# A change to a kernel

A Trainium2 kernel in raw Bass. Each change is traced through the code before it is run; then its result is given, and at the end why.

## The kernel

This version passes the check below. Parts that the changes do not touch are left out, as marked.

~~~python
from contextlib import ExitStack
import numpy as np
import concourse.bass as bass
from concourse import mybir
F32 = mybir.dt.float32
F32R = mybir.dt.float32r
ALU = mybir.AluOpType
ACT = mybir.ActivationFunctionType
AX_X = mybir.AxisListType.X
P = 128
BATCH, SEQ, DM = 2, 1024, 256
TOKENS = BATCH * SEQ
CT = 512
KC = DM // P
SHARED, EXPERTS, EXPERT_H, TOP_K = 512, 8, 128, 2
SU = SHARED // P
UNITS = SU + EXPERTS
def split_products(nc, out, lhs, rhs, first, last):
    for i, (x, y) in enumerate(((0, 0), (0, 1), (1, 0))):
        mm = nc.tensor.matmul(out, lhs[x], rhs[y], start=first and i == 0, stop=last and i == 2)
    return mm
def wait(eng, semaphore, value):
    if isinstance(value, int) and value <= 0:
        return
    eng.wait_ge(semaphore, value)
def moe_phase(nc, a, cond):
    with ExitStack() as ctx:
        def sb(name, shape, dtype=F32):
            return ctx.enter_context(nc.sbuf_tensor("moe_" + name, shape, dtype))
        def ps(name, shape):
            return ctx.enter_context(nc.psum_tensor("moe_" + name, shape, F32))
        def sem(name):
            return ctx.enter_context(nc.semaphore("moe_" + name))
# ... lines 34 to 62 left out
        bias = sb("bias", [P, EXPERTS])
        ident, tri = sb("ident", [P, P]), sb("tri", [P, EXPERTS, EXPERTS])
# ... lines 65 to 73 left out
        first = ps("first", [P, 3, 2, CT])
# ... lines 75 to 78 left out
        high_done, split_done = sem("high_done"), sem("split_done")
# ... lines 80 to 83 left out
        t_done, summed, comb_ready = sem("t_done"), sem("summed"), sem("comb_ready")
# ... lines 85 to 116 left out
        def _(pe):
            pe.wait_ge(loaded_router, 3 * 16)
            pe.wait_ge(wide_made, 1)
            for b in range(BATCH):
                for k in range(KC):
                    mm = nc.tensor.matmul(t_part[:, b, :], temb_wide[:, k, b, :], rout_t[:, k, :],
                                          start=(k == 0), stop=(k == KC - 1))
            mm.then_inc(t_done, 1)
            for t in range(NT):
                if t % (CT // P) == 0:
                    pe.wait_ge(loaded_x[t * P // CT], 16)
                for k in range(KC):
                    mm = nc.tensor.matmul(logits[:, t, :], xT[:, k, t * P:(t + 1) * P], rout[:, k, :],
                                          start=(k == 0), stop=(k == KC - 1))
            mm.then_inc(logits_done, 1)
            pe.wait_ge(ident_done, 1)
            def chunk(c, first_chunk=False):
                xs = [[x_s[i][:, k, bass.ds(c * CT, CT)] for i in range(2)] for k in range(KC)]
                def hidden(u):
                    if first_chunk:
                        pe.wait_ge(split_done, SW3 if u < SU else RW1)
                        if u == 1:
                            pe.wait_ge(summed, 1)
                    elif u == 0:
                        pe.wait_ge(split_done, X1 + c - 1)
# ... lines 142 to 145 left out
                    for k in range(KC):
                        mm = split_products(nc, value, [w[:, k, u * P:(u + 1) * P] for w in w1_s], xs[k], k == 0, k == KC - 1)
                    mm.then_inc(first_done, 1)
                    if u < SU:
                        for k in range(KC):
                            mm = split_products(nc, factor, [w[:, k, u * P:(u + 1) * P] for w in w3_s], xs[k],
                                                k == 0, k == KC - 1)
                    else:
                        for t in range(CT // P):
                            for i in range(2):
                                gates = comb_s[i][:, t, u - SU:u - SU + 1].to_broadcast([P, P])
                                mm = nc.tensor.matmul(factor[:, t * P:(t + 1) * P], gates, ident_s[:],
                                                      start=(i == 0), stop=(i == 1))
                    mm.then_inc(first_done, 1)
                def project(u):
                    if first_chunk:
                        pe.wait_ge(split_done, SW2 if u < SU else RW2)
                    pe.wait_ge(hid_split, UNITS * c + u + 1)
                    for cc in range(KC):
                        if u == 0:
                            wait(pe, second_read, KC * c)
                        mm = split_products(nc, second[:, cc, :], [w[:, u, cc * P:(cc + 1) * P] for w in w2_s],
                                            [h[:, u % HB, :] for h in hid_s], u == 0, u == UNITS - 1)
                        if u == UNITS - 1:
                            mm.then_inc(second_done, 1)
                        elif cc == KC - 1:
                            mm.then_inc(hid_used, 1)
# ... lines 173 to 182 left out
        def _(act):
            def high(s):
# ... lines 185 to 190 left out
                nc.scalar.activation(part(s, 0), SPLITS[s][0], ACT.Copy).then_inc(high_done, 1)
# ... lines 192 to 194 left out
            nc.scalar.activation(ident_s[:], ident[:], ACT.Copy).then_inc(ident_done, 1)
            act.wait_ge(summed, 1)
            nc.scalar.activation(prob[:], score[:], ACT.Sigmoid).then_inc(probs_done, 1)
            def high_hidden(c, u):
# ... lines 199 to 201 left out
                else:
                    wait(act, second_done, KC * c)
                nc.scalar.activation(hid_s[0][:, u % HB, :], hid[:, u % 2, :], ACT.Copy).then_inc(hid_high, 1)
            def chunk(c, first_chunk=False):
# ... lines 206 to 215 left out
                for cc in range(KC):
                    act.wait_ge(second_done, KC * c + cc + 1)
                    wait(act, stored[0][cc], 16 * c)
                    wait(act, turned_back, KC * (c - 1) + cc + 1)
                    nc.scalar.activation(out_sb[:, cc, :], second[:, cc, :], ACT.Copy,
                                         scale=1.0 / (1 + TOP_K)).then_inc(second_read, 1)
# ... lines 222 to 225 left out
        def _(pool):
            for s in range(len(SPLITS)):
                pool.wait_ge(high_done, s + 1)
                nc.gpsimd.tensor_tensor(part(s, 1), SPLITS[s][0], part(s, 0).bitcast(F32), ALU.subtract
                                        ).then_inc(split_done, 1)
        @block.vector
        def _(dve):
# ... lines 233 to 247 left out
            step.then_inc(summed, 1)
# ... lines 249 to 269 left out
            def chunk(c):
                wait(dve, first_done, 2 * UNITS * c)
                whole = comb[:, bass.ds(c * (CT // P), CT // P), :]
                nc.vector.tensor_copy(comb_s[0][:], whole).then_inc(comb_ready, 1)
# ... lines 274 to 276 left out
                def low_hidden(u):
                    dve.wait_ge(hid_high, UNITS * c + u + 1)
                    nc.vector.tensor_tensor(hid_s[1][:, u % HB, :], hid[:, u % 2, :], hid_s[0][:, u % HB, :].bitcast(F32),
                                            ALU.subtract).then_inc(hid_split, 1)
                for u in range(UNITS):
                    dve.wait_ge(first_done, 2 * (UNITS * c + u) + 2)
                    dve.wait_ge(act_done, UNITS * c + u + 1)
                    wait(dve, hid_split, UNITS * c + u - 1)
                    nc.vector.tensor_tensor(hid[:, u % 2, :], act_h[:, u % 2, :], first[:, u % 3, 1, :],
                                            ALU.mult).then_inc(hid_done, 1)
# ... lines 287 to 289 left out
                for cc in range(KC):
                    dve.wait_ge(second_read, KC * c + cc + 1)
                    wait(dve, stored[1][cc], 16 * c)
# ... lines 293 to 296 left out
DIN, NST, DTR, TAPS = 512, 16, 16, 4
DC = DIN // P
GROUPS = 2 * BATCH
HALVES = SEQ // CT
PASSES = 2
Q = DC // PASSES
RG = 4
NR = NST // RG
UB = PASSES * NST * Q
BLOCKS = GROUPS * HALVES
HCR = 12
# ... lines 308 to 327 stand in the diff
    def step(k, p):
        return [use for q in range(Q) for use in ((0, ("dt", k, p, q)), (1, ("z", k, p, q)))]
    order = feed(0)
    for k in range(BLOCKS):
# ... lines 332 to 340 left out
    for bank, use in order:
        count[bank] += 1
        uses[use] = count[bank]
    return uses
def mamba_phase(nc, a, cond, bc_rows, y_all):
    with ExitStack() as ctx:
        def sb(name, shape):
            return ctx.enter_context(nc.sbuf_tensor("scan_" + name, shape, F32))
        def ps(name, shape):
            return ctx.enter_context(nc.psum_tensor("scan_" + name, shape, F32))
        def sem(name):
            return ctx.enter_context(nc.semaphore("scan_" + name))
# ... lines 353 to 356 left out
        ident = sb("ident", [P, P])
# ... lines 358 to 393 left out
        def _(sp):
# ... lines 395 to 405 left out
            def rows(k):
# ... lines 407 to 409 left out
                for r in range(RG):
                    wait(sp, dbu_done, PASSES * NST * (k - 1) + NST + NR * (r + 1))
                    wait(sp, hc_done, UB * (k - 1) + Q * (NST + NR * (r + 1)))
# ... lines 413 to 423 left out
            sp.dma_start(ident[:], a["ident"]).then_inc(ident_in, 16)
# ... lines 425 to 444 left out
        def _(pe):
            def claim(bank, *key):
                wait(pe, bank_free[bank], USES[key] - 1)
            def in_proj(k, dc):
# ... lines 449 to 452 left out
                for c in range(KC):
                    mm = nc.tensor.matmul(pb[:, dc % 2, :], inw[:, c, dc * P:(dc + 1) * P], xin[:, c, :],
                                          start=(c == 0), stop=(c == KC - 1))
                mm.then_inc(bank_ready[dc % 2], 1)
            def x_proj(k):
# ... lines 458 to 460 left out
                for dc in range(DC):
                    mm = nc.tensor.matmul(pb[0:DTR + 2 * NST, 0, :], xw[:, dc, :], uc[:, k % UCR, dc, :],
                                          start=(dc == 0), stop=(dc == DC - 1))
                mm.then_inc(bank_ready[0], 1)
            def dt_z(k, p, q):
# ... lines 466 to 472 left out
                for c in range(KC):
                    mm = nc.tensor.matmul(pb[:, 1, :], inw[:, c, DIN + dc * P:DIN + (dc + 1) * P], xin[:, c, :],
                                          start=(c == 0), stop=(c == KC - 1))
                mm.then_inc(bank_ready[1], 1)
            def out_proj(k, cc):
# ... lines 478 to 481 left out
                for dc in range(DC):
                    mm = nc.tensor.matmul(pb[:, cc, :], outw[:, dc, cc * P:(cc + 1) * P], uc[:, k % UCR, dc, :],
                                          start=(dc == 0), stop=(dc == DC - 1))
                mm.then_inc(bank_ready[cc], 1)
            def add_states(k, p, n):
                for q in range(Q):
                    s = UB * k + (p * NST + n) * Q + q
                    pe.wait_ge(hc_done, s + 1)
                    if n == 0 and q == 0:
                        wait(pe, y_read, Q * (PASSES * k + p))
# ... lines 492 to 515 left out
        def _(act):
            def conv_in(k, dc):
                v = k // HALVES % 2
                bank = dc % 2
# ... lines 520 to 522 left out
                nc.scalar.activation(uc[:, k % UCR, dc, :], pb[:, bank, :], ACT.Identity,
                                     scale=cw[:, v, dc, TAPS - 1:TAPS], bias=cb[:, v, dc]
# ... lines 525 to 533 left out
            def soft_in(k, p, q):
# ... lines 535 to 537 left out
                bias = dtb[:, k // HALVES % 2, dc]
# ... lines 539 to 552 left out
            def decay(k, p, n):
                if n == 0:
                    act.wait_ge(delta_done, Q * (PASSES * k + p + 1))
                for q in range(Q):
                    s = UB * k + (p * NST + n) * Q + q
                    wait(act, hc_done, s - HSR + 1)
                    nc.scalar.activation(hs[:, s % HSR, :], delta[:, p, q, :], ACT.Exp,
                                         scale=neg_a[:, k // HALVES % 2, Q * p + q, n:n + 1]).then_inc(da_done, 1)
# ... lines 561 to 601 left out
        def _(pool):
# ... lines 603 to 613 left out
            def inputs(k, p, n):
# ... lines 615 to 619 left out
                wait(pool, scan_done, Q * (m - DBR + 1))
                row = bc[:, n // NR, 0, n % NR, :].unsqueeze(1).to_broadcast([P, Q, CT])
                nc.gpsimd.tensor_tensor(dbu[:, m % DBR], du[:, p], row, ALU.mult).then_inc(dbu_done, 1)
# ... lines 623 to 642 left out
        def _(dve):
            def tap(k, dc, t):
# ... lines 645 to 649 left out
                nc.vector.scalar_tensor_tensor(uc[:, k % UCR, dc, :], u[:, dc, lo:lo + CT],
                                               cw[:, k // HALVES % 2, dc, t:t + 1], uc[:, k % UCR, dc, :],
                                               ALU.mult, ALU.add).then_inc(conv, 1)
            def silu(k, dc):
                dve.wait_ge(th_done, DC * k + dc + 1)
                nc.vector.scalar_tensor_tensor(uc[:, k % UCR, dc, :], th[:, dc % 2, :], 1.0, uc[:, k % UCR, dc, :],
                                               ALU.add, ALU.mult).then_inc(uc_done, 1)
            def gate_in(k, p, q):
                dve.wait_ge(thz_done, Q * (PASSES * k + p) + q + 1)
                wait(dve, yg_done, Q * (PASSES * (k - 1) + p) + q + 1)
                nc.vector.scalar_tensor_tensor(sz[:, p, q, :], thz[:, q, :], 1.0, pb[:, 1, :], ALU.add, ALU.mult
                                               ).then_inc(bank_free[1], 1)
            def skip_add(k, p, q):
                dc = Q * p + q
                dve.wait_ge(ysum_done, UB * k + (p + 1) * NST * Q - Q + q + 1)
                nc.vector.scalar_tensor_tensor(uc[:, k % UCR, dc, :], uc[:, k % UCR, dc, :],
                                               dp[:, k // HALVES % 2, dc],
                                               ysum[:, q, :], ALU.mult, ALU.add).then_inc(y_read, 1)
# ... lines 668 to 683 left out
            def weigh(k, p, n, q):
# ... lines 685 to 688 left out
                wait(dve, ysum_done, s - HCR + 1)
# ... lines 690 to 708 left out
            nc.vector.tensor_scalar(cw[:], cw[:], 0.5, None, ALU.mult).then_inc(zeroed, 1)
            nc.vector.tensor_scalar(cb[:], cb[:], 0.5, None, ALU.mult).then_inc(zeroed, 1)
            dve.wait_ge(neg_done, 1)
            dve.wait_ge(zeroed, 3)
            nc.vector.tensor_scalar(neg_a[:], neg_a[:], -1.0, None, ALU.mult).then_inc(neg_done, 1)
# ... lines 714 to 731 left out
def mamba_inputs(i):
# ... lines 733 to 735 left out
    def cols(v):
        return np.ascontiguousarray(np.moveaxis(v.reshape(DC, P, *v.shape[1:]), 0, 1))
# ... lines 738 to 745 left out
NEXP, SLOTS = 64, 32
NP = NEXP * SLOTS
NCH = NP // CT
MT = SEQ // P
JT = CT // P
# ... lines 751 to 757 stand in the diff
        def ps(name, shape):
            return ctx.enter_context(nc.psum_tensor("mix_" + name, shape, F32))
        def sem(name):
            return ctx.enter_context(nc.semaphore("mix_" + name))
        NC, CB = TOKENS // CT, SEQ // CT
        gw, pw = sb("gw", [P, 2 * KC, DM]), sb("pw", [P, KC, DM])
# ... lines 764 to 766 left out
        dif = sb("dif", [P, NC, KC, CT])
        gate, y = (sb(n, [P, 2, KC, CT]) for n in ("gate", "y"))
        mag, share = sb("mag", [P, 2, SEQ]), sb("share", [P, 2, SEQ])
        cum, ones = sb("cum", [P, SEQ]), sb("ones", [P, SEQ])
# ... lines 771 to 776 stand in the diff
        loaded_w, loaded_c = sem("loaded_w"), sem("loaded_c")
        loaded_y = [sem(f"loaded_y{c}") for c in range(NC)]
        loaded_x = [sem(f"loaded_x{b}") for b in range(BATCH)]
# ... lines 780 to 786 stand in the diff
            lo = b * SEQ + (CB - 1 - h) * CT
            return t[:, k, lo:lo + CT][:, ::-1]
        TG = MT // 2
        block = ctx.enter_context(nc.Block())
        @block.sync
        def _(sp):
            for dst, name in ((gw, "gatew"), (gb, "gateb")):
                sp.dma_start(dst[:], a[name]).then_inc(loaded_w, 16)
            for c in range(NC):
# ... lines 796 to 799 left out
                sp.dma_start(yb[:, :, b * SEQ + hb * CT:b * SEQ + (hb + 1) * CT],
                             y_all[2 * b + 1][:, :, hb * CT:(hb + 1) * CT]).then_inc(loaded_y[c], 16)
                if c == 0:
                    for dst, name in ((pw, "projw"), (prb, "projb"), (rv, "temb_T"), (kept["ident"], "ident")):
                        sp.dma_start(dst[:], a[name]).then_inc(loaded_c, 16)
                if h == 0:
                    sp.dma_start(x1[:, :, b * SEQ:(b + 1) * SEQ], a["xT"][:, :, b * SEQ:(b + 1) * SEQ]
                                 ).then_inc(loaded_x[b], 16)
            sp.dma_start(kept["phi"][:], a["phi"]).then_inc(kept["loaded_phi"], 16)
            for b in range(BATCH):
                for j in range(TG):
                    sp.wait_ge(turn_read[j % 2], b * TG + j // 2 + 1)
                    sp.dma_start(x1_rows[:, b, 2 * j:2 * j + 2, :], turn_sb[:, j % 2, :].rearrange("p (m d) -> p m d", m=2)
                                 ).then_inc(x1_stored[j % 2], 16)
            for q in range(2):
                sp.wait_ge(x1_stored[q], 16 * BATCH * TG // 2)
        @block.tensor
        def _(pe):
            def gates(c):
# ... lines 819 to 821 left out
                for cc in range(KC):
                    for k in range(2 * KC):
                        rhs = yf[:, k, c * CT:(c + 1) * CT] if k < KC else backward(yb, k - KC, c)
                        mm = nc.tensor.matmul(pg[:, c % 2, cc, :], gw[:, k, cc * P:(cc + 1) * P], rhs,
                                              start=(k == 0), stop=(k == 2 * KC - 1))
                    mm.then_inc(gate_mm, 1)
            def project(c):
                pe.wait_ge(y_done, KC * (c + 1))
                for cc in range(KC):
                    if c >= 1:
                        pe.wait_ge(res_done, KC * (c - 1) + cc + 1)
                    for k in range(KC):
                        mm = nc.tensor.matmul(pp[:, cc, :], pw[:, k, cc * P:(cc + 1) * P], y[:, c % 2, k, :],
                                              start=(k == 0), stop=(k == KC - 1))
                    mm.then_inc(proj_mm, 1)
            def turn(g):
                b, kind, j = g // (2 * TG), g // TG % 2, g % TG
                if kind == 0:
                    pe.wait_ge(res_done, KC * CB * (b + 1))
                else:
                    pe.wait_ge(xm_done, KC * (b + 1))
                if g >= 2:
                    pe.wait_ge(turn_read[g % 2], g // 2)
                for q in range(4):
                    cc, m = q % 2, 2 * j + q // 2
                    src = x1[:, cc, b * SEQ:(b + 1) * SEQ] if kind == 0 else xm_t[:, cc, b, :]
                    mm = nc.tensor.transpose(tr[:, g % 2, q * P:(q + 1) * P], src[:, m * P:(m + 1) * P], kept["ident"][:])
                mm.then_inc(turned, 1)
# ... lines 850 to 864 left out
        def _(act):
            def sigmoids(c):
                for cc in range(KC):
# ... lines 868 to 870 left out
                    nc.scalar.activation(gate[:, c % 2, cc, :], pg[:, c % 2, cc, :], ACT.Sigmoid, bias=gb[:, cc:cc + 1]
                                         ).then_inc(gate_done, 1)
            def magnitudes(b, cc):
                u = KC * b + cc
                act.wait_ge(res_done, KC * CB * (b + 1) - (KC - 1 - cc))
                wait(act, xm_done, u - 1)
                nc.scalar.activation(mag[:, cc, :], x1[:, cc, b * SEQ:(b + 1) * SEQ], ACT.Abs,
                                     accum_out=stat[:, u, 0:1]).then_inc(mag_done, 1)
            def shares(b, cc):
                u = KC * b + cc
                act.wait_ge(sum_inv, u + 1)
                nc.scalar.activation(share[:, cc, :], mag[:, cc, :], ACT.Exp, scale=stat[:, u, 2:3],
                                     accum_out=stat[:, u, 3:4]).then_inc(exp2_done, 1)
            def turned_out(g):
                b, kind, j = g // (2 * TG), g // TG % 2, g % TG
                act.wait_ge(turned, g + 1)
                if kind == 0:
                    if b or j >= 2:
# ... lines 889 to 896 stand in the diff
            for cc in range(KC):
                magnitudes(0, cc)
            for cc in range(KC):
                shares(0, cc)
            sigmoids(2)
            sigmoids(3)
            for g in range(TG):
                turned_out(g)
            for cc in range(KC):
                magnitudes(1, cc)
# ... lines 907 to 914 stand in the diff
            nc.gpsimd.memset(below[:, 0:1], 1.0).then_inc(chain, 1)
            for c in range(NC):
                for k in range(KC):
# ... lines 918 to 923 stand in the diff
            def link(ins):
                links[0] += 1
                ins.then_inc(chain, 1)
                dve.wait_ge(chain, links[0])
            def mix(c):
                for k in range(KC):
                    dve.wait_ge(gate_done, KC * c + k + 1)
                    dve.wait_ge(dif_done, KC * c + k + 1)
                    nc.vector.tensor_tensor(dif[:, c, k, :], dif[:, c, k, :], gate[:, c % 2, k, :], ALU.mult
                                            ).then_inc(mul_done, 1)
                for k in range(KC):
# ... lines 935 to 937 left out
                    nc.vector.tensor_tensor(y[:, c % 2, k, :], dif[:, c, k, :], backward(yb, k, c), ALU.add
                                            ).then_inc(y_done, 1)
            def residual(c):
                dve.wait_ge(loaded_x[c // CB], 16)
                for cc in range(KC):
                    dve.wait_ge(proj_mm, KC * c + cc + 1)
                    nc.vector.scalar_tensor_tensor(x1[:, cc, c * CT:(c + 1) * CT], pp[:, cc, :], prb[:, cc:cc + 1],
                                                   x1[:, cc, c * CT:(c + 1) * CT], ALU.add, ALU.add).then_inc(res_done, 1)
            def two_over_sum(b, cc):
# ... lines 947 to 949 left out
                nc.vector.tensor_scalar(stat[:, u, 2:3], stat[:, u, 1:2], 2.0, None, ALU.mult).then_inc(sum_inv, 1)
            def threshold(b, cc):
# ... lines 952 to 961 left out
                link(nc.vector.tensor_scalar(s[:, 6:7], below[:, SEQ:SEQ + 1], 3.0e38, s[:, 5:6], ALU.mult, ALU.add))
                nc.vector.scalar_tensor_tensor(xm_t[:, cc, b, :], mag[:, cc, :], s[:, 6:7],
                                               x1[:, cc, b * SEQ:(b + 1) * SEQ], ALU.is_ge, ALU.mult).then_inc(xm_done, 1)
# ... lines 965 to 975 left out
            residual(2)
            residual(3)
            threshold(0, 1)
            for cc in range(KC):
# ... lines 980 to 1000 stand in the diff
            return ctx.enter_context(nc.semaphore("ffn_" + name))
        et = sb("et", [P, BATCH, JT, SEQ])
# ... lines 1003 to 1010 stand in the diff
        nmax = sb("nmax", [P, NCH + 1, MT, BATCH])
        lmax = sb("lmax", [P, MT, BATCH])
        drop = sb("drop", [P, NCH, MT, BATCH])
# ... lines 1014 to 1020 stand in the diff
        oy = ps("oy", [P, CT])
# ... lines 1022 to 1028 stand in the diff
        out_done, acc_done = sem("out_done"), sem("acc_done")
        small = sem("small")
        w_loaded = [sem(f"w_loaded{j}") for j in range(JT)]
        res_loaded = [sem(f"res_loaded{j}") for j in range(2)]
        res_done = sem("res_done")
        stored = [sem(f"stored{s}") for s in range(2)]
        block = ctx.enter_context(nc.Block())
        @block.sync
        def _(sp):
            sp.dma_start(ebias[:], a["ebias"]).then_inc(loaded_b, 16)
            for j in range(JT):
                sp.dma_start(wt[:, j], a["ew"][j]).then_inc(w_loaded[j], 16)
            with sp.Fori(1, NCH) as c:
                for j in range(JT):
# ... lines 1043 to 1048 stand in the diff
                sp.dma_start(xres[:, m % 2], x1_rows[:, :, m, :]).then_inc(res_loaded[m % 2], 16)
                if m >= 1:
                    sp.wait_ge(res_done, m)
                    sp.dma_start(out[:, (m - 1) * P:m * P, :].rearrange("b p d -> p b d"), xres[:, (m - 1) % 2]
                                 ).then_inc(stored[(m - 1) % 2], 16)
            sp.wait_ge(res_done, MT)
            sp.dma_start(out[:, (MT - 1) * P:MT * P, :].rearrange("b p d -> p b d"), xres[:, (MT - 1) % 2]
# ... lines 1056 to 1059 left out
        def _(pe):
            pe.wait_ge(kept["loaded_phi"], 16)
            def logits(c, m):
                wait(pe, l_copied, BATCH * (MT * c + m))
                for b in range(BATCH):
                    for k in range(KC):
                        mm = nc.tensor.matmul(lg[:, b, :], xm_t[:, k, b, m * P:(m + 1) * P],
                                              phi[:, k, bass.ds(c * CT, CT)], start=(k == 0), stop=(k == KC - 1))
                    mm.then_inc(l_done, 1)
            def combine(c, m, last=False):
                if m == 0:
                    pe.wait_ge(y_sb, JT * (c + 1))
                elif last:
                    pe.wait_ge(acc_done, MT * c + m - 1)
                else:
                    wait(pe, acc_done, MT * c + m)
                bank = (oy, tb)[m % 2] if last else oy
                for b in range(BATCH):
                    for j in range(JT):
                        mm = nc.tensor.matmul(bank[:, b * DM:(b + 1) * DM], et[:, b, j, m * P:(m + 1) * P], y[:, j, b, :],
# ... lines 1080 to 1117 stand in the diff
                for b in range(BATCH):
                    for k in range(KC):
                        for n in range(XPT):
                            mm = nc.tensor.matmul(bank[n * SLOTS:(n + 1) * SLOTS, b * DM:(b + 1) * DM],
                                                  slots[:, b, k, j * P + n * SLOTS:j * P + (n + 1) * SLOTS],
                                                  wt[:, j, n, k, :], start=(k == 0), stop=(k == KC - 1),
                                                  tile_position=(0, n * SLOTS))
                mm.then_inc(y_mm, 1)
            def chunk(c, first):
                for m in range(MT):
                    logits(c, m)
# ... lines 1129 to 1138 stand in the diff
            for m in range(MT):
                combine(NCH - 1, m, last=True)
        @block.scalar
        def _(act):
            def turn_out(c, m):
                act.wait_ge(et_turned, 2 * (MT * c + m) + 1)
                wait(act, out_done, MT * (c - 1) + m + 1)
                nc.scalar.activation(et[:, 0, :, m * P:(m + 1) * P], tb[:].rearrange("p (j s) -> p j s", j=JT),
                                     ACT.Copy).then_inc(et_act, 1)
            def chunk(c):
                for m in range(MT):
                    t = MT * c + m
                    wait(act, diff_done, t - 1)
                    for b in range(BATCH):
# ... lines 1153 to 1160 stand in the diff
                    act.wait_ge(nm_ready, t + 1)
                    wait(act, et_turned, 2 * (t - 1))
                    for b in range(BATCH):
                        nc.scalar.activation(ex[:, m % 2, b, :], lsb[:, m % 2, b, :], ACT.Exp,
                                             bias=nmax[:, bass.ds(c + 1, 1), m, b],
                                             accum_out=part[:, bass.ds(c, 1), m, b]).then_inc(exp_done, 1)
                    nc.scalar.activation(alpha[:, bass.ds(c, 1), m, :], drop[:, bass.ds(c, 1), m, :], ACT.Exp
                                         ).then_inc(alpha_done, 1)
                turn_out(c, MT - 1)
# ... lines 1170 to 1176 stand in the diff
                chunk(c)
        @block.gpsimd
        def _(pool):
            nc.gpsimd.memset(nmax[:, 0], FAR).then_inc(init_done, 1)
            nc.gpsimd.memset(acc[:], 0.0).then_inc(init_done, 1)
        @block.vector
        def _(dve):
            links = [0]
            def link(ins):
# ... lines 1186 to 1195 stand in the diff
                dve.wait_ge(alpha_done, MT * c + m + 1)
                bank = (oy, tb)[m % 2] if last else oy
                for b in range(BATCH):
                    step = nc.vector.scalar_tensor_tensor(acc[:, m, b, :], acc[:, m, b, :], alpha[:, bass.ds(c, 1), m, b],
                                                          bank[:, b * DM:(b + 1) * DM], ALU.mult, ALU.add)
                step.then_inc(acc_done, 1)
            def chunk(c, first):
                for m in range(MT):
                    t = MT * c + m
                    dve.wait_ge(l_copied, BATCH * (t + 1))
                    nc.vector.tensor_reduce(lmax[:, m, :], lsb[:, m % 2], AX_X, ALU.max, negate=True).then_inc(small, 1)
                    dve.wait_ge(small, 2 * t + 1)
                    nc.vector.tensor_tensor(nmax[:, bass.ds(c + 1, 1), m, :].rearrange("p o b -> p (o b)"),
                                            nmax[:, bass.ds(c, 1), m, :].rearrange("p o b -> p (o b)"), lmax[:, m, :],
                                            ALU.min).then_inc(small, 1)
# ... lines 1211 to 1233 stand in the diff
                for j in range(JT):
                    dve.wait_ge(y_mm, JT * c + j + 1)
                    bank = oy if j % 2 == 0 else tb
                    nc.vector.tensor_tensor(y[:, j], bank[:].rearrange("p (b e) -> p b e", b=BATCH),
                                            ebias[:, bass.ds(c * JT + j, 1), :].to_broadcast([P, BATCH, DM]), ALU.add
# ... lines 1239 to 1241 left out
            with dve.Fori(1, NCH) as c:
                chunk(c, False)
            dve.wait_ge(alpha_done, MT * NCH)
            dve.wait_ge(exp_done, 2 * MT * NCH)
            link(nc.vector.tensor_copy(den[:], part[:, 0]))
            for c in range(1, NCH):
                link(nc.vector.tensor_tensor(den[:], den[:], alpha[:, c], ALU.mult))
                link(nc.vector.tensor_tensor(den[:], den[:], part[:, c], ALU.add))
            link(nc.vector.reciprocal(rden[:], den[:]))
            for m in range(MT):
                add_output(NCH - 1, m, last=True)
                dve.wait_ge(acc_done, MT * (NCH - 1) + m + 1)
                dve.wait_ge(res_loaded[m % 2], 16 * (m // 2 + 1))
                for b in range(BATCH):
                    last = nc.vector.scalar_tensor_tensor(xres[:, m % 2, b, :], acc[:, m, b, :], rden[:, m, b:b + 1],
# ... lines 1257 to 1270 left out
def rows(w, k=P):
    w = np.asarray(w)
    return np.ascontiguousarray(w.reshape(w.shape[0] // k, k, -1).transpose(1, 0, 2))
def moe_inputs(i):
    g = {k: np.asarray(v) for k, v in i.items()}
    return {
        "xT": rows(g["x"].reshape(TOKENS, DM).T), "temb_T": rows(g["cond_1024"].T),
# ... lines 1278 to 1280 left out
        "rw1T": rows(g["L0_cond_rw1"].transpose(2, 0, 1).reshape(DM, -1)),
        "rw2T": np.ascontiguousarray(g["L0_cond_rw2"].transpose(2, 0, 1)),
    }
def mix_and_ffn(nc, a, y_all, x1_rows, out):
    with ExitStack() as ctx:
        kept = {name: ctx.enter_context(nc.sbuf_tensor(name, shape, F32)) for name, shape in (
# ... lines 1287 to 1294 stand in the diff
        ffn_phase(nc, a, x1_rows, kept, out)
def build(nc, a, out):
    cond = nc.dram_tensor("cond", [GROUPS, P, KC, SEQ], F32).ap()
    bc_rows = nc.dram_tensor("bc_rows", [GROUPS * HALVES, 2 * NST, CT], F32).ap()
    y_all = nc.dram_tensor("y_all", [GROUPS, P, KC, SEQ], F32).ap()
    x1_rows = nc.dram_tensor("x1_rows", [P, BATCH, MT, DM], F32).ap()
# ... lines 1301 to 1303 left out
def kernel(**inputs):
# ... lines 1305 to 1309 left out
    a = {k[3:]: nc.dram_tensor(k, v.shape, F32, kind="ExternalInput").ap() for k, v in arrays.items()}
    out = nc.dram_tensor("out", [BATCH, SEQ, DM], F32, kind="ExternalOutput").ap()
# ... lines 1312 to 1314 left out
~~~

## The check

Each version is built for the chip and then run in the instruction-level simulator with its race detector on. The run must end, and the outputs must be finite and agree with the reference within bounds. A version can fail by a data race, a semaphore race, a deadlock, NaN or inf, wrong values, a read of memory that it has not written, or a refusal by the build. The simulator fills memory that was never written with NaN and refuses most reads of bytes that still belong to an earlier tile. The race detector takes semaphore waits and drains, with what follows from them, as order. Queue order serves between TensorE's matmuls and transposes, except in the row-tile case below; on another engine it does not order a compute instruction's write after an earlier compute instruction's read, whatever the distance. It also counts as data races, when nothing orders them, two engines on one PSUM bank and 32-partition quadrant, reads included; two matmuls from different row tiles of one tiling mode into one bank and quadrant; and two Pool instructions in which different Q7 cores both read or both write the same 16 partitions, the cores being counted from each operand's start partition. A wait on an engine's compute instruction covers its earlier compute instructions. Most reads of SBUF or PSUM bytes last written under another tensor's name are refused, padding included.

## Change 1, to the kernel above

~~~diff
--- before.py
+++ after.py
@@ -308,20 +308,20 @@
 HSR = 4
 DBR = 3
 UCR = 3
-IN_AT = (6, 8, 10, 12)
+IN_AT = (5, 7, 8, 11)
 OUT_AT = (13, 15)
-X_AT, DT_AT = 19, (22, 24)
-CONV_AT = (9, 11, 13, 15)
-TANH_AT = (13, 15, 17, 19)
+X_AT, DT_AT = 18, (21, 24)
+CONV_AT = (9, 11, 12, 15)
+TANH_AT = (13, 16, 17, 19)
 SCALE_AT = (17, 19)
-SOFT_AT = (2, 5)
+SOFT_AT = (3, 5)
 ROWS_AT, NEXT_SOFT_AT = 22, (25, 27)
 STEP_AT, NEXT_STEP_AT = 9, 30
 GATE_OUT_AT = 3
-TAP_AT = (20, 24, 28, 32)
-SILU_AT = (27, 31, 35, 39)
-GATE_AT, NEXT_GATE_AT = (5, 10), (49, 55)
-ADD_AT = (2, 3)
+TAP_AT = (17, 22, 26, 29)
+SILU_AT = (27, 31, 35, 37)
+GATE_AT, NEXT_GATE_AT = (5, 9), (50, 55)
+ADD_AT = (1, 2)
 def bank_uses():
     def feed(k):
         return [(dc % 2, ("u", k, dc)) for dc in range(DC)] + [(0, ("x", k))] + step(k, 0)
@@ -751,7 +751,7 @@
 XPT = P // SLOTS
 FAR = 1.0e30
 def mix_phase(nc, a, y_all, x1_rows, x1_stored, kept):
-    xm_t, xm = kept["xm_t"], kept["xm"]
+    xm_t, xm_s = kept["xm_t"], kept["xm_s"]
     with ExitStack() as ctx:
         def sb(name, shape):
             return ctx.enter_context(nc.sbuf_tensor("mix_" + name, shape, F32))
@@ -771,6 +771,8 @@
         below = sb("below", [P, SEQ + 1])
         stat = sb("stat", [P, BATCH * KC, 8])
         turn_sb = sb("turn_sb", [P, 2, CT])
+        whole = sb("whole", [P, 2, CT])
+        junk = sb("junk", [P, SEQ])
         pg = ps("pg", [P, 2, KC, CT])
         pp = ps("pp", [P, KC, CT])
         tr = ps("tr", [P, 2, CT])
@@ -780,7 +782,7 @@
         gate_mm, gate_done, dif_done, mul_done, y_done = (sem(n) for n in ("gate_mm", "gate_done", "dif_done", "mul_done", "y_done"))
         proj_mm, res_done = sem("proj_mm"), sem("res_done")
         mag_done, sum_inv, exp2_done, xm_done, chain = (sem(n) for n in ("mag_done", "sum_inv", "exp2_done", "xm_done", "chain"))
-        turned = sem("turned")
+        turned, turn_high, low_done, summed = (sem(n) for n in ("turned", "turn_high", "low_done", "summed"))
         turn_read = [sem(f"turn_read{q}") for q in range(2)]
         def backward(t, k, c):
             b, h = divmod(c, CB)
@@ -889,8 +891,18 @@
                         act.wait_ge(x1_stored[j % 2], 16 * (b * TG // 2 + j // 2))
                     nc.scalar.activation(turn_sb[:, j % 2, :], tr[:, g % 2, :], ACT.Copy).then_inc(turn_read[g % 2], 1)
                 else:
-                    nc.scalar.activation(xm[:, b, 2 * j:2 * j + 2, :], tr[:, g % 2, :].rearrange("p (m d) -> p m d", m=2),
-                                         ACT.Copy).then_inc(turn_read[g % 2], 1)
+                    high = nc.scalar.activation(xm_s[0][:, b, 2 * j:2 * j + 2, :],
+                                                tr[:, g % 2, :].rearrange("p (m d) -> p m d", m=2), ACT.Copy)
+                    if b == 0:
+                        wait(act, low_done, j - 1)
+                        nc.scalar.activation(whole[:, j % 2, :], tr[:, g % 2, :], ACT.Copy).then_inc(turn_read[g % 2], 1)
+                    else:
+                        high.then_inc(turn_high, 1)
+            def half_sums(b):
+                for cc in range(KC):
+                    wait(act, summed, KC * b + cc)
+                    nc.scalar.activation(junk[:], xm_t[:, cc, b, :], ACT.Copy, scale=0.5,
+                                         accum_out=kept["half_sum"][:, cc, b:b + 1]).then_inc(summed, 1)
             act.wait_ge(loaded_w, 2 * 16)
             sigmoids(0)
             sigmoids(1)
@@ -907,8 +919,10 @@
             for cc in range(KC):
                 shares(1, cc)
             for g in range(TG, 4 * TG):
-                if g < 3 * TG or g % 2 == 0:
-                    turned_out(g)
+                turned_out(g)
+                if g == 3 * TG - 1:
+                    half_sums(0)
+            half_sums(1)
         @block.gpsimd
         def _(pool):
             nc.gpsimd.memset(ones[:], 1.0).then_inc(chain, 1)
@@ -918,6 +932,13 @@
                     pool.wait_ge(loaded_y[c], 2 * 16)
                     nc.gpsimd.tensor_tensor(dif[:, c, k, :], yf[:, k, c * CT:(c + 1) * CT], backward(yb, k, c),
                                             ALU.subtract).then_inc(dif_done, 1)
+            for j in range(TG):
+                g = TG + j
+                pool.wait_ge(turn_read[g % 2], g // 2 + 1)
+                tile = (slice(None), 0, slice(2 * j, 2 * j + 2), slice(None))
+                nc.gpsimd.tensor_tensor(xm_s[1][tile], whole[:, j % 2, :].rearrange("p (m d) -> p m d", m=2),
+                                        xm_s[0][tile].bitcast(F32), ALU.subtract).then_inc(low_done, 1)
+            pool.wait_ge(low_done, TG)
         @block.vector
         def _(dve):
             links = [2]
@@ -980,21 +1001,22 @@
                 two_over_sum(1, cc)
             for cc in range(KC):
                 threshold(1, cc)
-            for g in range(3 * TG + 1, 4 * TG, 2):
-                b, kind, j = g // (2 * TG), g // TG % 2, g % TG
-                dve.wait_ge(turned, g + 1)
-                nc.vector.tensor_copy(xm[:, b, 2 * j:2 * j + 2, :], tr[:, g % 2, :].rearrange("p (m d) -> p m d", m=2)
-                                      ).then_inc(turn_read[g % 2], 1)
+            for j in range(TG):
+                g = 3 * TG + j
+                dve.wait_ge(turn_high, j + 1)
+                tile = (slice(None), 1, slice(2 * j, 2 * j + 2), slice(None))
+                nc.vector.tensor_tensor(xm_s[1][tile], tr[:, g % 2, :].rearrange("p (m d) -> p m d", m=2),
+                                        xm_s[0][tile].bitcast(F32), ALU.subtract).then_inc(turn_read[g % 2], 1)
 def mix_inputs(i):
     g = {k: np.asarray(v) for k, v in i.items()}
     return {"gatew": rows(g["L0_attn_gate_w"]), "projw": rows(g["L0_attn_proj_w"]),
             "gateb": np.ascontiguousarray(g["L0_attn_gate_b"].reshape(KC, P).T),
             "projb": np.ascontiguousarray(g["L0_attn_proj_b"].reshape(KC, P).T)}
 def ffn_phase(nc, a, x1_rows, kept, out):
-    xm_t, xm, phi, ident = (kept[n] for n in ("xm_t", "xm", "phi", "ident"))
+    xm_t, xm_s, half_sum, phi, ident = (kept[n] for n in ("xm_t", "xm_s", "half_sum", "phi", "ident"))
     with ExitStack() as ctx:
-        def sb(name, shape):
-            return ctx.enter_context(nc.sbuf_tensor("ffn_" + name, shape, F32))
+        def sb(name, shape, dtype=F32):
+            return ctx.enter_context(nc.sbuf_tensor("ffn_" + name, shape, dtype))
         def ps(name, shape):
             return ctx.enter_context(nc.psum_tensor("ffn_" + name, shape, F32))
         def sem(name):
@@ -1003,8 +1025,9 @@
         wt = sb("wt", [P, JT, XPT, KC, DM])
         ebias = sb("ebias", [P, NP // P, DM])
         lsb = sb("lsb", [P, 2, BATCH, CT])
-        diff, tanh = sb("diff", [P, 2, CT]), sb("tanh", [P, 2, CT])
-        disp, ex = sb("disp", [P, 2, BATCH, CT]), sb("ex", [P, 2, BATCH, CT])
+        tanh = sb("tanh", [P, 2, CT])
+        tanh_s = [sb(f"tanh_s{i}", [P, 2, CT], F32R) for i in range(2)]
+        ex = sb("ex", [P, 2, BATCH, CT])
         slots = sb("slots", [P, BATCH, KC, CT])
         y = sb("y", [P, JT, BATCH, DM])
         acc = sb("acc", [P, MT, BATCH, DM])
@@ -1014,7 +1037,7 @@
         alpha = sb("alpha", [P, NCH, MT, BATCH])
         part = sb("part", [P, NCH, MT, BATCH])
         den, rden = sb("den", [P, MT, BATCH]), sb("rden", [P, MT, BATCH])
-        xres = sb("xres", [P, 2, BATCH, DM])
+        xres = ex[:, :, :, 0:DM]
         lg = ps("lg", [P, BATCH, CT])
         sl = ps("sl", [P, BATCH, KC, CT])
         tb = ps("tb", [P, CT])
@@ -1022,7 +1045,7 @@
         loaded_b, chain = sem("loaded_b"), sem("chain")
         init_done, alpha_done = sem("init_done"), sem("alpha_done")
         l_done, l_copied, nm_ready, diff_done = sem("l_done"), sem("l_copied"), sem("nm_ready"), sem("diff_done")
-        tanh_done, disp_done, exp_done = sem("tanh_done"), sem("disp_done"), sem("exp_done")
+        tanh_done, split_done, exp_done = sem("tanh_done"), sem("split_done"), sem("exp_done")
         slots_step, sl_act, sl_dve = sem("slots_step"), sem("sl_act"), sem("sl_dve")
         et_turned, et_act, et_dve = sem("et_turned"), sem("et_act"), sem("et_dve")
         y_mm, y_sb = sem("y_mm"), sem("y_sb")
@@ -1043,6 +1066,7 @@
                     sp.wait_ge(y_mm, JT * (c - 1) + j + 1)
                     sp.dma_start(wt[:, j], a["ew"][bass.ds(c * JT + j, 1)].rearrange("o p n k e -> (o p) n k e")
                                  ).then_inc(w_loaded[j], 16)
+            sp.wait_ge(et_turned, 2 * MT * NCH)
             for m in range(MT):
                 if m >= 2:
                     sp.wait_ge(stored[m % 2], 16 * (m // 2))
@@ -1080,38 +1104,42 @@
                                               start=(j == 0), stop=(j == JT - 1))
                 mm.then_inc(out_done, 1)
             def gather(c, m, b):
-                pe.wait_ge(disp_done, 2 * (MT * c + m) + b + 1)
+                pe.wait_ge(split_done, 2 * (MT * c + m) + 2)
                 if m == 0 and b == 0:
                     wait(pe, sl_act, KC * c)
                     wait(pe, sl_dve, KC * c)
                 for cc in range(KC):
-                    mm = nc.tensor.matmul(sl[:, b, cc, :], xm[:, b, m, cc * P:(cc + 1) * P], disp[:, m % 2, b, :],
-                                          start=(m == 0), stop=(m == MT - 1))
+                    mm = split_products(nc, sl[:, b, cc, :], [x[:, b, m, cc * P:(cc + 1) * P] for x in xm_s],
+                                        [w[:, m % 2, :] for w in tanh_s], m == 0, m == MT - 1)
                 mm.then_inc(slots_step, 1)
-            def turn(c, m, b):
+            def turn(c, m, b, first):
                 pe.wait_ge(exp_done, 2 * (MT * c + m) + b + 1)
-                if b == 0:
+                bank = oy if first and b == 1 else tb
+                if first:
+                    wait(pe, (et_act, et_dve)[b], MT * c + m)
+                elif b == 0:
                     wait(pe, et_dve, MT * c + m)
                     if m == 0:
                         wait(pe, y_sb, JT * c)
                 else:
                     pe.wait_ge(et_act, MT * c + m + 1)
                 for j in range(JT):
-                    mm = nc.tensor.transpose(tb[:, j * P:(j + 1) * P], ex[:, m % 2, b, j * P:(j + 1) * P], ident[:])
+                    mm = nc.tensor.transpose(bank[:, j * P:(j + 1) * P], ex[:, m % 2, b, j * P:(j + 1) * P], ident[:])
                 mm.then_inc(et_turned, 1)
-            def tile_rest(c, m):
-                gather(c, m, 0)
-                turn(c, m, 0)
-                gather(c, m, 1)
-                turn(c, m, 1)
-            def experts(c, j):
+            def tile_rest(c, m, first):
+                for b in range(BATCH):
+                    gather(c, m, b)
+                    turn(c, m, b, first)
+            def experts(c, j, first):
                 pe.wait_ge(w_loaded[j], 16 * (c + 1))
                 if j == 0:
                     pe.wait_ge(sl_act, KC * (c + 1))
                     pe.wait_ge(sl_dve, KC * (c + 1))
                     wait(pe, acc_done, MT * c)
+                    if first:
+                        pe.wait_ge(et_dve, MT)
                 elif j == 1:
-                    pe.wait_ge(et_dve, MT * (c + 1))
+                    pe.wait_ge(et_act if first else et_dve, MT * (c + 1))
                 else:
                     pe.wait_ge(y_sb, JT * c + j - 1)
                 bank = oy if j % 2 == 0 else tb
@@ -1129,10 +1157,10 @@
                     if not first:
                         combine(c - 1, m)
                     if m >= 1:
-                        tile_rest(c, m - 1)
-                tile_rest(c, MT - 1)
+                        tile_rest(c, m - 1, first)
+                tile_rest(c, MT - 1, first)
                 for j in range(JT):
-                    experts(c, j)
+                    experts(c, j, first)
             chunk(0, True)
             with pe.Fori(1, NCH) as c:
                 chunk(c, False)
@@ -1153,8 +1181,7 @@
                         act.wait_ge(l_done, BATCH * t + b + 1)
                         nc.scalar.activation(lsb[:, m % 2, b, :], lg[:, b, :], ACT.Copy).then_inc(l_copied, 1)
                     act.wait_ge(diff_done, t + 1)
-                    wait(act, disp_done, 2 * (t - 1))
-                    nc.scalar.activation(tanh[:, m % 2, :], diff[:, m % 2, :], ACT.Tanh, scale=0.5
+                    nc.scalar.activation(tanh[:, m % 2, :], tanh[:, m % 2, :], ACT.Tanh, scale=0.5
                                          ).then_inc(tanh_done, 1)
                     if m >= 1:
                         turn_out(c, m - 1)
@@ -1170,7 +1197,8 @@
                 act.wait_ge(slots_step, 2 * MT * (c + 1) - 1)
                 wait(act, y_mm, JT * c)
                 for cc in range(KC):
-                    nc.scalar.activation(slots[:, 0, cc, :], sl[:, 0, cc, :], ACT.Copy).then_inc(sl_act, 1)
+                    nc.scalar.activation(slots[:, 0, cc, :], sl[:, 0, cc, :], ACT.Identity, scale=-0.5,
+                                         bias=half_sum[:, cc, 0:1]).then_inc(sl_act, 1)
             act.wait_ge(init_done, 1)
             chunk(0)
             with act.Fori(1, NCH) as c:
@@ -1186,10 +1214,11 @@
                 links[0] += 1
                 ins.then_inc(chain, 1)
                 dve.wait_ge(chain, links[0])
-            def turn_out(c, m):
+            def turn_out(c, m, first):
                 dve.wait_ge(et_turned, 2 * (MT * c + m) + 2)
                 wait(dve, out_done, MT * (c - 1) + m + 1)
-                nc.vector.tensor_copy(et[:, 1, :, m * P:(m + 1) * P], tb[:].rearrange("p (j s) -> p j s", j=JT)
+                bank = oy if first else tb
+                nc.vector.tensor_copy(et[:, 1, :, m * P:(m + 1) * P], bank[:].rearrange("p (j s) -> p j s", j=JT)
                                       ).then_inc(et_dve, 1)
             def add_output(c, m, last=False):
                 dve.wait_ge(out_done, MT * c + m + 1)
@@ -1211,23 +1240,25 @@
                     dve.wait_ge(small, 2 * t + 2)
                     nc.vector.tensor_tensor(drop[:, bass.ds(c, 1), m, :], nmax[:, bass.ds(c + 1, 1), m, :],
                                             nmax[:, bass.ds(c, 1), m, :], ALU.subtract).then_inc(nm_ready, 1)
-                    wait(dve, tanh_done, t - 1)
-                    nc.vector.tensor_tensor(diff[:, m % 2, :], lsb[:, m % 2, 1, :], lsb[:, m % 2, 0, :], ALU.subtract
+                    wait(dve, split_done, 2 * (t - 1))
+                    nc.vector.tensor_tensor(tanh[:, m % 2, :], lsb[:, m % 2, 1, :], lsb[:, m % 2, 0, :], ALU.subtract
                                             ).then_inc(diff_done, 1)
                     if not first:
                         add_output(c - 1, m)
                     dve.wait_ge(tanh_done, t + 1)
                     wait(dve, slots_step, 2 * (t - 1))
-                    for b, sign in enumerate((-0.5, 0.5)):
-                        nc.vector.tensor_scalar(disp[:, m % 2, b, :], tanh[:, m % 2, :], sign, 0.5, ALU.mult, ALU.add
-                                                ).then_inc(disp_done, 1)
+                    nc.vector.tensor_copy(tanh_s[0][:, m % 2, :], tanh[:, m % 2, :]).then_inc(split_done, 1)
+                    dve.wait_ge(split_done, 2 * t + 1)
+                    nc.vector.tensor_tensor(tanh_s[1][:, m % 2, :], tanh[:, m % 2, :], tanh_s[0][:, m % 2, :].bitcast(F32),
+                                            ALU.subtract).then_inc(split_done, 1)
                     if m >= 1:
-                        turn_out(c, m - 1)
+                        turn_out(c, m - 1, first)
                 dve.wait_ge(slots_step, 2 * MT * (c + 1))
                 wait(dve, y_mm, JT * c)
                 for cc in range(KC):
-                    nc.vector.tensor_copy(slots[:, 1, cc, :], sl[:, 1, cc, :]).then_inc(sl_dve, 1)
-                turn_out(c, MT - 1)
+                    nc.vector.tensor_scalar(slots[:, 1, cc, :], sl[:, 1, cc, :], 0.5, half_sum[:, cc, 1:2], ALU.mult, ALU.add
+                                            ).then_inc(sl_dve, 1)
+                turn_out(c, MT - 1, first)
                 if first:
                     dve.wait_ge(init_done, 2)
                     dve.wait_ge(loaded_b, 16)
@@ -1287,8 +1318,9 @@
             ("ident", [P, P]),
             ("phi", [P, KC, NP]),
             ("xm_t", [P, KC, BATCH, SEQ]),
-            ("xm", [P, BATCH, MT, DM]),
+            ("half_sum", [P, KC, BATCH]),
         )}
+        kept["xm_s"] = [ctx.enter_context(nc.sbuf_tensor(f"xm_s{i}", [P, BATCH, MT, DM], F32R)) for i in range(2)]
         kept["loaded_phi"] = ctx.enter_context(nc.semaphore("loaded_phi"))
         x1_stored = [ctx.enter_context(nc.semaphore(f"x1_stored{q}")) for q in range(2)]
         mix_phase(nc, a, y_all, x1_rows, x1_stored, kept)
~~~

### Trace

**Step 1. Hunks in order.**
- Scan constants: IN_AT, X_AT, DT_AT, CONV_AT, TANH_AT, SOFT_AT, TAP_AT, SILU_AT, GATE_AT, NEXT_GATE_AT, ADD_AT move by up to three slots.
- Mix names: `xm` becomes `xm_s`; `whole` and `junk` are new; semaphores `turn_high`, `low_done`, `summed` are new.
- Mix ACT: high half, `whole` copy, `half_sums`. Mix Pool: low half for b=0. Mix DVE: low half for b=1.
- FFN buffers: `diff` and `disp` go, `tanh_s` comes, `xres` becomes a slice of `ex`; `split_done` replaces `disp_done`.
- FFN SP: a wait on `et_turned` before the `xres` loads.
- FFN PE: `gather` with split products; the first chunk's b=1 transposes go to `oy`; `experts` gets new waits.
- FFN ACT and DVE: tanh in place, split, slots with `half_sum`.
- `kept`: `half_sum`, and two F32R `xm_s`.

**Step 2. Scan slots.** Could the moved slots close a cycle? PE order stays in_proj 5, 7, 8, 11, out 13, 15, x 18, dt 21, 24, the old order, so the bank claim numbers keep their sequence. ACT at slot A has issued decays up to n=A, whose `wait(act, hc_done, s - HSR + 1)` asks at most 2A-2 (A=9: s=19, 16). A DVE slot X, taken as one unit per slot, has X-1 weighs behind it if weigh lags by one.
- Tap 17 against conv 9: 16 against 16. Tap 29 against conv 15: 28 against 28.
- Silu 31 against tanh 16: 30 against 30. Silu 37 against tanh 19: 36 against 36.
- Gate 5 and 9 against soft 3 and 5: 4 against 4 and 8 against 8.

These are equalities. The old pair 25 and 49 gave 48 against 48 as well, though the loops that place the slots are left out, so the lag itself is unproved. For PE, `wait(dve, ysum_done, s - HCR + 1)` leaves DVE 11 units of lead: PE held at in_proj slot 8 for conv 9 has ysum about 16, so DVE reaches unit 26, and 16 is enough. ADD_AT 1 needs ysum 31 of the pass before, hence hc_done 31, already produced. Data order comes from counted waits, not slots. No cycle appears in the printed lines; some risk remains.

**Step 3. Mix turns, TG=4.** For g=4 (b=0, j=0) ACT writes `xm_s[0]`, then `whole[:,0]`, then turn_read[0] becomes 3. Pool waits `turn_read[g % 2], g // 2 + 1` = 3, which covers both writes. At j=2 ACT rewrites `whole[:,0]`; is Pool finished with it? `wait(act, low_done, j - 1)` asks 1, which is Pool's j=0. At j=3 it asks 2. Pool reads SBUF only, all from partition 0.

For g=12 (b=1), ACT reads bank 0 of `tr` and raises turn_high to 1. DVE waits 1, then reads the same bank and increments turn_read[0] to 7. PE's turn 14 waits 7. ACT's next read is on bank 1. Two engines share a bank only after a wait. SP's kind-0 waits keep their counts, since each g still increments exactly once.

**Step 4. half_sums.** After g=11 ACT has seen `turned` 12, and PE waited `xm_done` 2 for b=0 at g=4; after g=15 it has seen 4 the same way. The `junk` overwrite waits summed 1, 2, 3. `half_sum[:, cc, b:b + 1]` is [P,1] and all four columns are written before the FFN reads them. Copy with a scale has a precedent in the code; the Trainium skill's activation-table page says the accumulator output works the same whichever table is read.

**Step 5. Space.** In FFN bytes: et 32768, wt 32768, ebias 16384, lsb 8192, tanh 4096, tanh_s 8192, ex 8192, slots 8192, y 8192, acc 16384, together 143360. The small ones are 320+64+256·3+64·2 = 1280. Kept is 512+16384+16384+16+32768 = 66064. The total is 210704. The Trainium skill's SBUF page puts usable space at about 208 KiB, 212992, so about 2.2 KiB remain, padding of 16 bytes included. Mix comes to about 126 KiB plus 64.5 KiB, which fits. PSUM stays at eight banks in each phase.

**Step 6. tanh and split.** DVE writes the difference into `tanh[:, m % 2]` after `split_done` 2(t-1), so both splits of t-2 have read it. ACT rewrites it after `diff_done` t+1; DVE reads after `tanh_done` t+1. The removed ACT wait on `disp_done` is replaced through the DVE wait before diff. `tanh_s` is rewritten after slots_step 2(t-1), so both gathers of t-2 are done; the low half waits 2t+1. `gather` asks 2t+2. At t=2, 8 and 31 the same counts hold. F32R producers and matmul forms follow `split_products`.

**Step 7. Value.** The weight for b=0 is 0.5-0.5·tanh, so slots are half_sum-0.5·sl; ACT has `scale=-0.5`, bias column 0. DVE has 0.5·sl plus column 1. Partitions are d within cc on both sides. `Identity` takes a pointer bias, as in `conv_in`.

**Step 8. First-chunk banks.** turn b=0 writes `tb` after et_act m, b=1 writes `oy` after et_dve m. ACT reads `tb`, DVE reads `oy`. Would PE start experts over unread data? j=0 waits `et_dve, MT` before `oy`; j=1 waits et_act 8 before `tb`. In chunk 1, turn m=0 asks y_sb 4 and the combine asks y_sb 4. Both `et` halves are known complete before that combine. DVE's turn_out(7) precedes its y_mm waits, so et_dve 8 arrives without PE's experts; ACT's turn_out(7) precedes its slots wait.

**Step 9. xres in ex.** Could a load hit `ex` that is still in use? SP waits et_turned 2·8·4=64, every transpose; PE waited exp_done for each, so ACT's writes are ordered too. SP's weight loop is already over. The name is the same tensor, and the DMA fills exactly the 256 columns read later.

**Step 10. Weighing.** No fault follows from the printed lines. The riskiest new access is the DMA into `ex`, closed by `sp.wait_ge(et_turned, 2 * MT * NCH)`. The remaining doubt is a deadlock from the equal-margin scan slots, whose placing loops are unseen, and the narrow SBUF margin. The forecast is a pass.

Verdict before the run: it passes the check (chance of passing: 82 in 100).

### Result

The version passed the check.

## Why change 1 passed

A near version was refused by the build:

~~~text
ValueError: I-9611 (InstTensorTensor): ins[0], tensor 'mix_tr', is in PSUM, which the Pool engine (nc.gpsimd) cannot read or write, and the compiler refuses it. Issue this instruction on nc.vector or nc.scalar, or give it a tensor in SBUF
  line 1312, in mix_and_ffn: mix_phase(nc, a, y_all, x1_rows, x1_stored, kept)
  line 926, in mix_phase: @block.gpsimd
  line 937, in _: turned_low(nc.gpsimd, pool, g)
  line 794, in turned_low: engine.tensor_tensor(xm_s[1][tile], tr[:, g % 2, :].rearrange("p (m d) -> p m d", m=2),
~~~

From that version to this one (the hunks that bear on the fault; 11 others are left out):

~~~diff
--- before.py
+++ after.py
@@ -772,4 +772,5 @@
         stat = sb("stat", [P, BATCH * KC, 8])
         turn_sb = sb("turn_sb", [P, 2, CT])
+        whole = sb("whole", [P, 2, CT])
         junk = sb("junk", [P, SEQ])
         pg = ps("pg", [P, 2, KC, CT])
@@ -782,5 +783,5 @@
         proj_mm, res_done = sem("proj_mm"), sem("res_done")
         mag_done, sum_inv, exp2_done, xm_done, chain = (sem(n) for n in ("mag_done", "sum_inv", "exp2_done", "xm_done", "chain"))
-        turned, turn_high, summed = sem("turned"), sem("turn_high"), sem("summed")
+        turned, turn_high, low_done, summed = (sem(n) for n in ("turned", "turn_high", "low_done", "summed"))
         turn_read = [sem(f"turn_read{q}") for q in range(2)]
         def backward(t, k, c):
@@ -788,10 +789,4 @@
             lo = b * SEQ + (CB - 1 - h) * CT
             return t[:, k, lo:lo + CT][:, ::-1]
-        def turned_low(engine, eng, g):
-            b, j = g // (2 * TG), g % TG
-            eng.wait_ge(turn_high, b * TG + j + 1)
-            tile = (slice(None), b, slice(2 * j, 2 * j + 2), slice(None))
-            engine.tensor_tensor(xm_s[1][tile], tr[:, g % 2, :].rearrange("p (m d) -> p m d", m=2),
-                                 xm_s[0][tile].bitcast(F32), ALU.subtract).then_inc(turn_read[g % 2], 1)
         TG = MT // 2
         block = ctx.enter_context(nc.Block())
@@ -897,6 +892,11 @@
                     nc.scalar.activation(turn_sb[:, j % 2, :], tr[:, g % 2, :], ACT.Copy).then_inc(turn_read[g % 2], 1)
                 else:
-                    nc.scalar.activation(xm_s[0][:, b, 2 * j:2 * j + 2, :],
-                                         tr[:, g % 2, :].rearrange("p (m d) -> p m d", m=2), ACT.Copy).then_inc(turn_high, 1)
+                    high = nc.scalar.activation(xm_s[0][:, b, 2 * j:2 * j + 2, :],
+                                                tr[:, g % 2, :].rearrange("p (m d) -> p m d", m=2), ACT.Copy)
+                    if b == 0:
+                        wait(act, low_done, j - 1)
+                        nc.scalar.activation(whole[:, j % 2, :], tr[:, g % 2, :], ACT.Copy).then_inc(turn_read[g % 2], 1)
+                    else:
+                        high.then_inc(turn_high, 1)
             def half_sums(b):
                 for cc in range(KC):
@@ -933,7 +933,11 @@
                     nc.gpsimd.tensor_tensor(dif[:, c, k, :], yf[:, k, c * CT:(c + 1) * CT], backward(yb, k, c),
                                             ALU.subtract).then_inc(dif_done, 1)
-            for g in range(TG, 4 * TG):
-                if g < 2 * TG or g >= 3 * TG and g % 2 == 0:
-                    turned_low(nc.gpsimd, pool, g)
+            for j in range(TG):
+                g = TG + j
+                pool.wait_ge(turn_read[g % 2], g // 2 + 1)
+                tile = (slice(None), 0, slice(2 * j, 2 * j + 2), slice(None))
+                nc.gpsimd.tensor_tensor(xm_s[1][tile], whole[:, j % 2, :].rearrange("p (m d) -> p m d", m=2),
+                                        xm_s[0][tile].bitcast(F32), ALU.subtract).then_inc(low_done, 1)
+            pool.wait_ge(low_done, TG)
         @block.vector
         def _(dve):
@@ -998,6 +1002,10 @@
             for cc in range(KC):
                 threshold(1, cc)
-            for g in range(3 * TG + 1, 4 * TG, 2):
-                turned_low(nc.vector, dve, g)
+            for j in range(TG):
+                g = 3 * TG + j
+                dve.wait_ge(turn_high, j + 1)
+                tile = (slice(None), 1, slice(2 * j, 2 * j + 2), slice(None))
+                nc.vector.tensor_tensor(xm_s[1][tile], tr[:, g % 2, :].rearrange("p (m d) -> p m d", m=2),
+                                        xm_s[0][tile].bitcast(F32), ALU.subtract).then_inc(turn_read[g % 2], 1)
 def mix_inputs(i):
     g = {k: np.asarray(v) for k, v in i.items()}
~~~

The riskiest change is placing the new low-half subtraction for b=0 on Pool, because its input comes from the PSUM tensor `tr`. The kernel stays legal because ACT first copies the bank to SBUF: `nc.scalar.activation(whole[:, j % 2, :], tr[:, g % 2, :], ACT.Copy)`. Pool then subtracts `xm_s[0][tile].bitcast(F32)` from `whole`. Order holds as well. Pool waits `turn_read[g % 2], g // 2 + 1` (3 at g=4), which also covers ACT's earlier write of `xm_s[0]`, and `wait(act, low_done, j - 1)` guards the reuse of `whole` at j=2 and j=3. For b=1 the PSUM read sits on DVE, after `turn_high`.

The near version called `turned_low(nc.gpsimd, pool, g)`, whose `engine.tensor_tensor` read `tr[:, g % 2, :]` directly, for g=4 to 7, 12 and 14. The message names exactly that operand: "ins[0], tensor 'mix_tr', is in PSUM, which the Pool engine (nc.gpsimd) cannot read or write". The deciding rule stands in the message, and the Trainium skill's PSUM page states the same: GpSimd has no access to PSUM.

On a chip. No chip run of this version is shown, and a pass in the simulator leaves that open.

The trace in hindsight. The forecast was right. Step 3 decided it: "Pool reads SBUF only", with the counts 3, 1, 2 and 7, all of which recount correctly.

Step 2 has one slip: "DVE reaches unit 26". With ysum at 16, `s - HCR + 1` admits s=27; this is harmless.

Step 5's 210704 bytes recount correctly. Its mix figure rests partly on left-out shapes, and step 2 rests on unseen placing loops and an assumed lag. The pass settles both doubts for this build and simulator: space sufficed and the scan slots did not deadlock. The remaining steps agree with the printed lines.

To carry over. When elementwise work is moved to Pool, check the memory of every operand: one in PSUM must first be copied to SBUF by ACT or DVE. Then check that the copy's completion and its buffer reuse are both waited on.
